# Group-normalized self-attention, then a pairwise-product convolution block, both with residuals

A Trainium2 kernel in raw Bass, and a series of changes to it. Each change is traced through the code, then its result is given.

Each engine runs its own program, and hand-placed semaphores order them. A setup phase scales and transposes the weights and takes the first batch's group statistics; Vector counts its steps on `set_dve`, and the values kept in `mark` tell Pool, ScalarE and PE how far it has come. For each of the `B` batches, ScalarE, Vector and Pool normalize `NCH` = 8 chunks into fp16 high and low parts `xh` and `xl`, through the two-buffer tile `xn`, and PE projects them to queries, keys and values. Attention then runs with row maxima found ahead of time, ScalarE exponentials in `SLOTS` = 4 slots, and sums in the four `acc` banks. The result is normalized again, projected, multiplied pairwise, projected back and added to the residual before the store.

## The inputs

The reference program's inputs, by name, type and shape:

~~~text
x: float32 [4, 256, 64, 64]
L0_conv_Wq: float32 [32, 256]
L0_conv_bq: float32 [32]
L0_conv_Wk: float32 [32, 256]
L0_conv_bk: float32 [32]
L0_conv_Wv: float32 [256, 256]
L0_conv_bv: float32 [256]
L0_conv_gamma: float32 [1]
L1_conv_w1: float32 [32, 256]
L1_conv_b1: float32 [32]
L1_conv_g1: float32 [32]
L1_conv_be1: float32 [32]
L1_conv_m1: float32 [32]
L1_conv_v1: float32 [32]
L1_conv_w2: float32 [256, 528]
L1_conv_b2: float32 [256]
L1_conv_g2: float32 [256]
L1_conv_be2: float32 [256]
L1_conv_m2: float32 [256]
L1_conv_v2: float32 [256]
~~~

## The kernel

This version passes the check below. Parts that the changes do not touch are left out, as marked.

~~~python
from contextlib import ExitStack
import concourse.bass as bass
from concourse import mybir
B, C, HW = 4, 256, 4096
CK = C // 8
MID = 32
PAIRS = MID * (MID + 1) // 2
P = 128
CH = 512
NCH = HW // CH
NT = HW // P
QT = CH // P
H2 = C // P
GROUP = 8
REM = PAIRS - 4 * P
W2C = 4 * P + 96
GN_EPS = 1e-5
BN_EPS = 1e-5
GN_MAX = 182.0
TINY = 1e-30
F16_TOP = 2.0 ** 15
QK_TOP = 2.0 ** 14
M_ROWS = (2.0 ** 14, 2.0 ** 3)
LO = 2.0 ** 11
EXP_SHIFT = 8.0
SLOTS = 4
LEAD = 5
V_BQ, V_BK, V_BV, V_GAMMA, V_B1, V_G1, V_BE1, V_M1, V_V1 = 0, 1, 2, 4, 5, 6, 7, 8, 9
V_B2, V_G2, V_BE2, V_M2, V_V2, V_FROW, V_N = 10, 12, 14, 16, 18, 20, 21
def build(nc, x, wq, wk, wv, w1, w2, vec, ident, gmean, sel, out):
    f32, f16 = mybir.dt.float32, mybir.dt.float16
    ACT = mybir.ActivationFunctionType
    ALU = mybir.AluOpType
    AX = mybir.AxisListType.X
    ds = bass.ds
    ctx = ExitStack()
    with ctx:
        def sb(name, shape, dt):
            return ctx.enter_context(nc.sbuf_tensor(name, shape, dt))
        def sem(name):
            return ctx.enter_context(nc.semaphore(name))
# ... lines 42 to 110 left out
        acc = [ctx.enter_context(nc.psum_tensor(f"acc{i}", [P, CH], f32)) for i in range(QT)]
        sps = [ctx.enter_context(nc.psum_tensor(f"sps{i}", [P, CH], f32)) for i in range(2)]
        tps = [ctx.enter_context(nc.psum_tensor(f"tps{i}", [P, CH], f32)) for i in range(2)]
# ... lines 114 to 158 left out
            def __init__(self, eng, s, base=0):
                self.eng, self.s, self.base, self.n = eng, s, base, 0
            def __call__(self, ins):
                ins.then_inc(self.s, 1)
                self.n += 1
                self.eng.wait_ge(self.s, self.base + self.n)
        AHEAD = 3
        LAST_PIECES = [(t, NCH - 1) for t in range(QT)] + [(QT, NCH - 2), (QT, NCH - 1)]
        FIRST_LAST = (NCH - 1) * LEAD - 1
        NORM_AT = NCH - 4
        SPLITS = NT - QT + 1
        NLOADS = 9
        GN_STEPS = 6
        M_STEPS = 4
        xv = x.rearrange("b (h p) n -> b p h n", p=P)
        ov = out.rearrange("b (h p) n -> b p h n", p=P)
        R_BANK = [acc[1], acc[2], acc[3], tps[0], tps[1]]
        Y_BANK = acc[0]
        Z_BANK = sps
# ... lines 178 to 180 left out
        def h_bank(c, k):
            return acc[2 * (c % 2) + k]
        @block.sync
        def _(sp):
# ... lines 185 to 187 left out
            for c in range(NCH):
                sp.dma_start(xa[:, :, c * CH:(c + 1) * CH], xv[0, :, :, c * CH:(c + 1) * CH]).then_inc(x_in[c], 16)
            def store(b, c):
                sp.wait_ge(res_ok, b * NCH + c + 1)
                sp.dma_start(ov[ds(b, 1), :, :, c * CH:(c + 1) * CH].rearrange("a p h n -> (a p) h n"),
                             og[:, c % 2]).then_inc(og_free[c % 2], 16)
# ... lines 194 to 208 left out
        def _(dve):
            V = nc.vector
            s = Steps(dve, set_dve)
            def col(k, n=1, p=P):
                return sc[0:p, k:k + n]
            def vc(k, n=1, p=P):
                return vs[0:p, k:k + n]
            carried = [0]
            def carry_wait():
                carried[0] = (carried[0] + 1) % 16
                V.memset(spare[:, carried[0]:carried[0] + 1], 0.0)
            counted = [0]
            def first_stats():
                c, h = divmod(counted[0], H2)
                counted[0] += 1
                if h == 0:
                    dve.wait_ge(x_in[c], 16)
                ins = V.bn_stats(bst[0][:, h, c], xa[:, h, c * CH:(c + 1) * CH])
                if counted[0] == H2 * NCH:
                    ins.then_inc(st_ok, 1)
            def s2(ins):
                ins.then_inc(set_dve, 1)
                s.n += 1
                if counted[0] < H2 * NCH:
                    first_stats()
                dve.wait_ge(set_dve, s.n)
            def magnitude(o, v, least, step=s):
                step(V.scalar_tensor_tensor(o, v, -1.0, v, ALU.mult, ALU.max))
                step(V.tensor_scalar(o, o, least, None, ALU.add))
            s(V.memset(gst[96:P, :], 0.0))
            mark["zeros"] = s.n
            dve.wait_ge(w_in, 16 * NLOADS)
            dve.wait_ge(set_pool, 1)
            s(V.tensor_scalar(col(K_W), vc(V_V1), BN_EPS, None, ALU.add))
            s(V.tensor_scalar(col(K_W + 1, 2), vc(V_V2, 2), BN_EPS, None, ALU.add))
# ... lines 244 to 246 left out
            s(V.tensor_reduce(col(K_NK, 1, 96), wkn[:], AX, ALU.add, apply_absolute_value=True))
            magnitude(col(K_U, 2, 96), vc(V_BQ, 2, 96), TINY)
            s(V.tensor_tensor(col(K_NQ, 2, 96), col(K_NQ, 2, 96), col(K_U, 2, 96), ALU.add))
            s(V.tensor_tensor(col(K_PR, 1, 96), col(K_NQ, 1, 96), col(K_NK, 1, 96), ALU.mult))
            mark["bounds"] = s.n
            dve.wait_ge(set_pe, 1)
            s(V.tensor_scalar(esc[:], tps[1][:, 0:1], GN_MAX ** 2 / QK_TOP ** 2, None, ALU.mult))
            s2(V.reciprocal(col(K_C2), esc[:]))
            s2(V.reciprocal(col(K_BB, 1, 96), col(K_NQ, 1, 96)))
            s2(V.scalar_tensor_tensor(col(K_T, 1, 96), col(K_NK, 1, 96), col(K_C2, 1, 96), col(K_BB, 1, 96),
                                     ALU.mult, ALU.mult))
            mark["ratio"] = s.n
            dve.wait_ge(set_pool, 3)
            s2(V.reciprocal(col(K_T, 1, 96), col(K_A, 1, 96)))
            s2(V.tensor_tensor(col(K_BB, 1, 96), col(K_T, 1, 96), col(K_C2, 1, 96), ALU.mult))
            s2(V.tensor_scalar(wqn[:], wqn[:], col(K_A, 1, 96), None, ALU.mult))
            s2(V.tensor_scalar(wkn[:], wkn[:], col(K_BB, 1, 96), None, ALU.mult))
            s2(V.tensor_tensor(bq[:], vc(V_BQ, 1, 96), col(K_A, 1, 96), ALU.mult))
            s2(V.tensor_tensor(bk[:], vc(V_BK, 1, 96), col(K_BB, 1, 96), ALU.mult))
            def moments(n, layer):
                g = Steps(dve, gn_dve, n * GN_STEPS)
                dve.wait_ge(st_ok, n + 1)
                carry_wait()
                for h in range(H2):
                    last = V.bn_aggr(bag[layer][:, h], bst[layer][:, h].rearrange("p c k -> p (c k)"))
                g(last)
                g(V.tensor_tensor(gmq[layer][:], bag[layer][:, :, 0], bag[layer][:, :, 0], ALU.mult))
                g(V.tensor_copy(gin[layer][:, :, 0], bag[layer][:, :, 0]))
                V.tensor_tensor(gin[layer][:, :, 1], bag[layer][:, :, 1], gmq[layer][:], ALU.add).then_inc(gn_in, 1)
            s2(V.tensor_reduce(col(K_RV, 2), wvn, AX, ALU.add, apply_absolute_value=True))
            s2(V.tensor_scalar(col(K_RV, 2), col(K_RV, 2), TINY, GN_MAX / F16_TOP, ALU.add, ALU.mult))
            s2(V.reciprocal(col(K_RW, 2), col(K_RV, 2)))
            for h in range(H2):
                s2(V.tensor_scalar(wvn[:, h], wvn[:, h], col(K_RW + h), None, ALU.mult))
            s2(V.tensor_scalar(vout[:], col(K_RV, 2), vc(V_GAMMA), None, ALU.mult))
            s2(V.tensor_scalar(gbv[:], vc(V_BV, 2), vc(V_GAMMA), None, ALU.mult))
            s2(V.tensor_scalar(mw[:, 4], mw[:, 0], 0.0, col(K_C2), ALU.mult, ALU.add))
            s2(V.tensor_scalar(mw[:, 4], mw[:, 4], EXP_SHIFT, None, ALU.mult))
            mark["scaled_qkv"] = s.n
            s2(V.tensor_reduce(col(K_MX, 2), w2n, AX, ALU.max, apply_absolute_value=True))
            s2(V.tensor_scalar(col(K_MX, 2), col(K_MX, 2), TINY, 2.0 ** -14, ALU.add, ALU.mult))
            s2(V.reciprocal(col(K_U, 2), col(K_MX, 2)))
            for h in range(H2):
                s2(V.tensor_scalar(w2n[:, h], w2n[:, h], col(K_U + h), None, ALU.mult))
# ... lines 291 to 304 left out
            mark["squares"] = s.n
            dve.wait_ge(set_act, 1)
            V.tensor_tensor(wqT[:, 1], acc[0][:, 0:192].rearrange("p (h c) -> p h c", h=2), wqT[:, 0], ALU.subtract)
            V.tensor_tensor(wkT[:, 1], acc[1][:, 0:192].rearrange("p (h c) -> p h c", h=2), wkT[:, 0], ALU.subtract)
            s2(V.tensor_tensor(wvT[:, 1], acc[2][:].rearrange("p (h c) -> p h c", h=2), wvT[:, 0], ALU.subtract))
            mark["weights_qkv"] = s.n
            while counted[0] < H2 * NCH:
                first_stats()
            moments(0, 0)
            dve.wait_ge(set_pe, 4)
            s2(V.tensor_scalar(col(K_T), tps[1][:, 8:9], 1.0 / F16_TOP, None, ALU.mult))
            s2(V.reciprocal(col(K_A2), col(K_T)))
            mark["square"] = s.n
            s2(V.tensor_tensor(col(K_INV2, 2), vc(V_G2, 2), col(K_W + 1, 2), ALU.mult))
            s2(V.tensor_tensor(t2[:], vc(V_B2, 2), vc(V_M2, 2), ALU.subtract))
            s2(V.tensor_tensor(t2[:], t2[:], col(K_INV2, 2), ALU.mult))
            s2(V.tensor_tensor(t2[:], t2[:], vc(V_BE2, 2), ALU.add))
            s2(V.tensor_tensor(col(K_INV2, 2), col(K_INV2, 2), col(K_MX, 2), ALU.mult))
            def variance(n, layer):
                g = Steps(dve, gn_dve, n * GN_STEPS + 3)
                gs, gq, gv = gsb[layer], gmq[layer], gve[layer]
                dve.wait_ge(gn_pe, n + 1)
                g(V.tensor_copy(gs[:].rearrange("p h k -> p (h k)"), Y_BANK[:, 0:4]))
                g(V.tensor_tensor(gq[:], gs[:, :, 0], gs[:, :, 0], ALU.mult))
                g(V.tensor_tensor(gv[:], gs[:, :, 1], gq[:], ALU.subtract))
                V.tensor_scalar(gv[:], gv[:], 0.0, GN_EPS, ALU.max, ALU.add).then_inc(gn_var, 1)
            def bias(n, layer):
                dve.wait_ge(gn_pow, n + 1)
                V.scalar_tensor_tensor(nbias[layer][:], gsb[layer][:, :, 0], -1.0, rstd[layer][:], ALU.mult,
                                       ALU.mult).then_inc(gn_ok, 1)
            def normed(b, c):
                at = slice(c * CH, (c + 1) * CH)
                dve.wait_ge(xl_ok, (b * 2 + 1) * NCH + c + 1)
                for h in range(H2 if c < AHEAD else 1):
                    last = V.tensor_scalar(xn[:, c % 2, h], xs[:, h, at], rstd[1][:, h:h + 1], nbias[1][:, h:h + 1],
                                           ALU.mult, ALU.add)
                last.then_inc(xn_dve, 1)
            def first_low(b, layer):
                dve.wait_ge(xh_ok, b * (2 * NCH) + layer * NCH + 1)
                for h in range(H2):
                    last = V.tensor_tensor(xl[:, h, 0:CH], xn[:, 0, h], xh[:, h, 0:CH], ALU.subtract)
                last.then_inc(xl_ok, 1)
            def query_low(n, c):
                at = slice(c * CH, (c + 1) * CH)
                dve.wait_ge(f_hi, n + 1)
                V.scalar_tensor_tensor(fst[64:96, at], sps[0][64:96, :], bq[64:96], fst[64:96, at],
                                       ALU.add, ALU.subtract).then_inc(f_lo, 1)
            def key_low(n, c):
                at = slice(c * CH, (c + 1) * CH)
                dve.wait_ge(g_hi, n + 1)
                V.scalar_tensor_tensor(gst[32:64, at], sps[1][32:64, :], bk[32:64], gst[32:64, at],
                                       ALU.add, ALU.subtract).then_inc(g_lo, 1)
            def value_low(n, c, k):
                dve.wait_ge(h_hi, 2 * n + k + 1)
                t = c * QT + 2 * k
                V.tensor_tensor(htl[:, t:t + 2], h_bank(c, k)[:].rearrange("p (t c) -> p t c", t=2),
                                hth[:, t:t + 2, 0:C], ALU.subtract).then_inc(h_lo, 1)
            def piece_max(n, tile, c, par):
                dve.wait_ge(t_mm, n + 1)
                V.reduce_max(mx[:, ds(tile, 1), c], tps[par][:], AX).then_inc(t_free, 1)
            def tile_max(n, tile, k):
                dve.wait_ge(t_free, n + 2)
                carry_wait()
                V.tensor_reduce(nm[:, k:k + 1], mx[:, ds(tile, 1)], AX, ALU.max, negate=True).then_inc(nm_ok, 1)
            def finish_block(n, J, half_):
                dve.wait_ge(o_mm, 2 * n + half_ + 1)
                at = ds(J * CH, CH)
                V.scalar_tensor_tensor(xs[:, half_, at], tps[1 - half_][:], vout[:, half_:half_ + 1],
                                       xa[:, half_, at], ALU.mult, ALU.add).then_inc(x1_ok, 1)
            def stats(n, J, half_):
                dve.wait_ge(x1_ok, 2 * n + half_ + 1)
                return V.bn_stats(bst[1][:, half_, ds(J, 1)].rearrange("p a k -> p (a k)"), xs[:, half_, ds(J * CH, CH)])
            def next_stats(b, c, h):
                dve.wait_ge(x_next, 16 * (b * NCH + c + 1))
                return V.bn_stats(bst[0][:, h, ds(c, 1)].rearrange("p a k -> p (a k)"), xa[:, h, ds(c * CH, CH)])
            def divide(b, J):
                n = b * NCH + J
                for j in range(QT):
                    if j + 1 < QT:
                        dve.wait_ge(acc_mm, n * (QT - 1) + j + 1)
                    else:
                        dve.wait_ge(p_free, SLOTS + (n + 1) * NT)
                    V.reciprocal(rinv[:, j:j + 1], acc[j][:, C:C + 1]).then_inc(rinv_ok, 1)
                for j in (2, 3):
                    dve.wait_ge(rinv_ok, n * QT + j + 1)
                    V.tensor_scalar(ot[:, j], acc[j][:, 0:C], rinv[:, j:j + 1], None, ALU.mult).then_inc(ot_dve, 1)
            def group(b, J, q, maxima=True, pending=True, finish=False, closing=False):
                k = J * QT + q
                T = b * (NT * NCH) + J * NT + q * 8
                N = b * (NT * NCH) + (k + LEAD) * 8
                for u in range(8):
                    dve.wait_ge(p32_ok, T + u + 1)
                    V.tensor_tensor(pl[:, u % SLOTS], p32[:, u % SLOTS], ph[:, u % SLOTS],
                                    ALU.subtract).then_inc(pl_ok, 1)
                    if closing and u == 7:
                        divide(b, J)
                    if u == 0 and pending:
                        piece_max(N - 1, k + LEAD - 1, 7, 1)
                        tile_max(N, k + LEAD - 1, (q + LEAD - 1) % QT)
                    if finish and u in (1, 2):
                        if u == 1:
                            dve.wait_ge(bv_ok, b + 1)
                        finish_block(b * NCH + J - 1, J - 1, u - 1)
                    if finish and u in (2, 3):
                        stats(b * NCH + J - 1, J - 1, u - 2)
                    if finish and u in (6, 7):
                        next_stats(b, J - 1, u - 6)
                    if maxima and u:
                        piece_max(N + u - 1, k + LEAD, u - 1, (u - 1) % 2)
            def products(n, g, par):
                rows = P if g < 4 else 96
                dve.wait_ge(sel_mm, 5 * n + g + 1)
                dve.wait_ge(y_ok, n + 1)
                V.tensor_tensor(pb[0:rows, g], ybig[0:rows, par], R_BANK[g][0:rows, :],
                                ALU.mult).then_inc(pb_ok, 1)
            def product_low(n, g):
                dve.wait_ge(qh_ok, 5 * n + g + 1)
                if g < 4:
                    V.scalar_tensor_tensor(ql[g], qh[g], -LO, pb[:, g], ALU.mult,
                                           ALU.add).then_inc(ql_ok, 1)
                else:
                    V.scalar_tensor_tensor(qh[g][64:96, :], qh[g][64:96, :], -LO, pb[64:96, g], ALU.mult,
                                           ALU.add).then_inc(ql_ok, 1)
            def y_low(n, par):
                dve.wait_ge(yh_ok, n + 1)
                V.scalar_tensor_tensor(yst[32:64, par], yst[32:64, par], -LO, ybig[32:64, par], ALU.mult,
                                       ALU.add).then_inc(yl_ok, 1)
            variance(0, 0)
            dve.wait_ge(set_act, 2)
            V.tensor_tensor(w1T[:, 1], acc[3][:, 0:256].rearrange("p (h c) -> p h c", h=2), w1T[:, 0], ALU.subtract)
            V.tensor_tensor(w2T[:, 1, 0:2], sps[0][:].rearrange("p (g c) -> p g c", g=2), w2T[:, 0, 0:2], ALU.subtract)
            V.tensor_tensor(w2T[:, 1, 2:4], sps[1][:].rearrange("p (g c) -> p g c", g=2), w2T[:, 0, 2:4], ALU.subtract)
            s(V.tensor_tensor(w2r[32:64, :], tps[0][32:64, 0:C], w2r[32:64, :], ALU.subtract))
            mark["weights"] = s.n
            bias(0, 0)
            dve.wait_ge(gn_ok, 1)
            for h in range(H2):
                last = V.tensor_scalar(xn[:, 0, h], xa[:, h, 0:CH], rstd[0][:, h:h + 1], nbias[0][:, h:h + 1],
                                       ALU.mult, ALU.add)
            s(last)
            first_low(0, 0)
            dve.wait_ge(set_pool, 4)
            s(V.tensor_tensor(col(K_T), col(K_AA), col(K_AA), ALU.mult))
            s(V.reciprocal(col(K_IA), col(K_T)))
            s(V.tensor_scalar(sc2[:], col(K_INV2, 2), col(K_IA), None, ALU.mult))
            s(V.tensor_scalar(col(K_AA), col(K_AA), LO, None, ALU.mult))
            s(V.tensor_tensor(col(K_T), col(K_INV1), col(K_RS1), ALU.mult))
            s(V.tensor_tensor(s1a[:], col(K_T), col(K_AA), ALU.mult))
            s(V.tensor_tensor(t1a[:], col(K_T1), col(K_AA), ALU.mult))
            with dve.Fori(0, B) as b:
                for c in range(NCH):
                    n = b * NCH + c
                    def early(t, c=c):
                        if c and t < LEAD:
                            i = (c - 1) * LEAD + t
                            piece_max(b * (NT * NCH) + i, t, c - 1, i % 2)
# ... lines 461 to 472 left out
                for i, (t, c) in enumerate(LAST_PIECES):
                    i += FIRST_LAST
                    piece_max(b * (NT * NCH) + i, t, c, i % 2)
                    if (t, c) == (QT - 1, NCH - 1):
                        dve.wait_ge(t_free, b * (NT * NCH) + i + 1 + 2)
                        carry_wait()
                        V.tensor_reduce(nm[:, 0:QT], mx[:, 0:QT], AX, ALU.max, negate=True).then_inc(nm_ok, QT)
                        value_low(b * NCH + NCH - 1, NCH - 1, 0)
                        value_low(b * NCH + NCH - 1, NCH - 1, 1)
# ... lines 482 to 499 left out
                moments(b * 2 + 1, 1)
                variance(b * 2 + 1, 1)
                bias(b * 2 + 1, 1)
                dve.wait_ge(gn_ok, b * 2 + 2)
                normed(b, 0)
                dve.wait_ge(xn_dve, b * NCH + 1)
                first_low(b, 1)
                for c in range(1, AHEAD):
                    normed(b, c)
                y_low(b * NCH, 0)
                products(b * NCH, 0, 0)
                products(b * NCH, 1, 0)
                for c in range(NCH):
# ... lines 513 to 541 left out
        def _(pool):
            nc.gpsimd.memset(exps[:, 0:3], -0.5).then_inc(xl_ok, 2)
            nc.gpsimd.memset(exps[:, 3:4], 0.5).then_inc(t_free, 2)
            nc.gpsimd.memset(mrow[:, 0:1], 0.0).then_inc(p_free, SLOTS)
            nc.gpsimd.memset(mrow[:, 1:2], 0.0).then_inc(ot_act, 2)
            nc.gpsimd.memset(ones[:, 0:P // 4], 1.0).then_inc(ot_dve, 2)
            nc.gpsimd.memset(mrow[:, 2:QT], 0.0).then_inc(m_ok, QT)
            nc.gpsimd.memset(hth[:, :, C:C + 1], 1.0).then_inc(og_free[0], 16)
            nc.gpsimd.memset(ones[:, P // 4:P // 2], 1.0).then_inc(og_free[1], 16)
            nc.gpsimd.memset(carrier[:], 0.0).then_inc(xn_act, 1)
            for i in range(2):
                nc.gpsimd.memset(mw[:, i], M_ROWS[i])
                nc.gpsimd.memset(mw[:, 2 + i], 1 / M_ROWS[i])
            nc.gpsimd.memset(ones[:, P // 2:], 1.0).then_inc(set_pool, 1)
            pool.wait_ge(set_pool, 1)
            pool.wait_ge(set_dve, mark["variances"])
            nc.gpsimd.tensor_tensor(sc[:, K_W:K_W + 3], sc[:, K_W:K_W + 3], exps[:, 0:3],
                                    ALU.pow).then_inc(set_pool, 1)
            pool.wait_ge(set_dve, mark["ratio"])
            nc.gpsimd.tensor_tensor(sc[0:96, K_A:K_A + 1], sc[0:96, K_T:K_T + 1], exps[0:96, 3:4],
                                    ALU.pow).then_inc(set_pool, 1)
            pool.wait_ge(set_dve, mark["square"])
            nc.gpsimd.tensor_tensor(sc[:, K_AA:K_AA + 1], sc[:, K_A2:K_A2 + 1], exps[:, 3:4],
                                    ALU.pow).then_inc(set_pool, 1)
            def power(n, layer):
                pool.wait_ge(gn_var, n)
                nc.gpsimd.tensor_tensor(rstd[layer][:], gve[layer][:], exps[:, 0:2], ALU.pow).then_inc(gn_pow, 1)
            def low(b, layer, c):
                at = slice(c * CH, (c + 1) * CH)
                pool.wait_ge(xh_ok, (b * 2 + layer) * NCH + c + 1)
                pool.wait_ge(xn_dve if layer else xn_act, b * NCH + c + 1)
                for h in range(H2):
                    last = nc.gpsimd.tensor_tensor(xl[:, h, at], xn[:, c % 2, h], xh[:, h, at], ALU.subtract)
                last.then_inc(xl_ok, 1)
            def split_max(n, k, splits):
                pool.wait_ge(nm_ok, n + 1)
                pool.wait_ge(m_ok, n + 1)
                wide = k.stop - k.start
                step = Steps(pool, m_pool, splits * M_STEPS)
                tt = nc.gpsimd.tensor_tensor
                def wt(i):
                    return mw[:, i, 0:wide]
# ... lines 584 to 588 left out
            def residual(b, c):
                pool.wait_ge(z_ok, 2 * (b * NCH + c + 1))
                pool.wait_ge(og_free[c % 2], 16 * (b * (NCH // 2) + c // 2 + 1))
                for h in range(H2):
                    last = nc.gpsimd.tensor_tensor(og[:, c % 2, h], xs[:, h, c * CH:(c + 1) * CH],
                                                   zt[:, c % 2, h], ALU.add)
                last.then_inc(res_ok, 1)
            power(1, 0)
            pool.wait_ge(xl_ok, 3)
            for c in range(1, AHEAD):
                low(0, 0, c)
            with pool.Fori(0, B) as b:
                for c in range(AHEAD, NCH):
                    low(b, 0, c)
                pool.wait_ge(xh_ok, b * (2 * NCH) + NCH)
                pool.wait_ge(xn_act, b * NCH + NCH)
                nc.gpsimd.tensor_tensor(carrier[:], exps[:, 0:1], exps[:, 0:1], ALU.mult)
                for h in range(H2):
# ... lines 607 to 612 left out
                power(b * 2 + 2, 1)
                pool.wait_ge(xl_ok, b * (2 * NCH) + NCH + 3)
                for c in range(1, AHEAD):
                    low(b, 1, c)
# ... lines 617 to 628 left out
        def _(act):
            A = nc.scalar.activation
            act.wait_ge(set_pool, 1)
            act.wait_ge(set_dve, mark["zeros"])
            act.wait_ge(w_in, 16 * NLOADS)
            A(fst[96:P, :], gst[96:P, :], ACT.Identity, bias=vs[96:P, V_FROW:V_FROW + 1])
            act.wait_ge(set_pe, 2)
            A(wqT[:, 0], acc[0][:, 0:192].rearrange("p (h c) -> p h c", h=2), ACT.Copy)
            A(wkT[:, 0], acc[1][:, 0:192].rearrange("p (h c) -> p h c", h=2), ACT.Copy)
            A(wvT[:, 0], acc[2][:].rearrange("p (h c) -> p h c", h=2), ACT.Copy).then_inc(set_act, 1)
            act.wait_ge(set_pe, 3)
            A(w1T[:, 0], acc[3][:, 0:256].rearrange("p (h c) -> p h c", h=2), ACT.Copy)
            A(w2T[:, 0, 0:2], sps[0][:].rearrange("p (g c) -> p g c", g=2), ACT.Copy)
            A(w2T[:, 0, 2:4], sps[1][:].rearrange("p (g c) -> p g c", g=2), ACT.Copy)
            A(w2r[:], tps[0][0:96, 0:C], ACT.Copy).then_inc(set_act, 1)
            act.wait_ge(set_act, 2)
            A(w2T[:, 2], w2T[:, 0], ACT.Copy, scale=1.0 / LO)
            A(w2r[64:96, :], w2r[64:96, :], ACT.Copy, scale=1.0 / LO).then_inc(set_act, 1)
            def high(b, layer, c, h):
                last = A(xh[:, h, c * CH:(c + 1) * CH], (xs if layer else xa)[:, h, c * CH:(c + 1) * CH],
                         ACT.Identity, bias=nbias[layer][:, h:h + 1], scale=rstd[layer][:, h:h + 1])
                if h == H2 - 1:
                    last.then_inc(xh_ok, 1)
            def normed(b, c, h):
                if h == 0:
                    act.wait_ge(xl_ok, b * (2 * NCH) + c + 1)
                last = A(xn[:, c % 2, h], xa[:, h, c * CH:(c + 1) * CH], ACT.Identity,
                         bias=nbias[0][:, h:h + 1], scale=rstd[0][:, h:h + 1])
                if h == H2 - 1:
                    last.then_inc(xn_act, 1)
            def norm(b, c):
                for h in range(H2):
                    high(b, 0, c, h)
                for h in range(H2):
                    normed(b, c, h)
            def project_high(n, c):
                at = slice(c * CH, (c + 1) * CH)
                act.wait_ge(f_mm, n + 1)
                A(fst[0:96, at], sps[0][0:96, :], ACT.Identity, bias=bq[:]).then_inc(f_hi, 1)
                act.wait_ge(g_mm, n + 1)
                A(gst[0:96, at], sps[1][0:96, :], ACT.Identity, bias=bk[:]).then_inc(g_hi, 1)
                for k in range(2):
                    act.wait_ge(h_mm, 2 * n + k + 1)
                    t = c * QT + 2 * k
                    A(hth[:, t:t + 2, 0:C], h_bank(c, k)[:].rearrange("p (t c) -> p t c", t=2),
                      ACT.Copy).then_inc(h_hi, 1)
            def divide(b, J):
                for j in (0, 1):
                    act.wait_ge(rinv_ok, (b * NCH + J) * QT + j + 1)
                    A(ot[:, j], acc[j][:, 0:C], ACT.Copy, scale=rinv[:, j:j + 1]).then_inc(ot_act, 1)
            def group(b, J, q, rows=True, finish=False):
                k = J * QT + q
                T = b * (NT * NCH) + J * NT + q * 8
                for u in range(8):
                    act.wait_ge(s_mm, T + u + 1)
                    act.wait_ge(p_free, T + u + 1)
                    A(ph[:, u % SLOTS], sps[u % 2][:], ACT.Exp, scale=esc[:]).then_inc(ph_ok, 1)
                    A(p32[:, u % SLOTS], sps[u % 2][:], ACT.Exp, scale=esc[:]).then_inc(p32_ok, 1)
                    if finish and u == 1:
                        divide(b, J - 1)
                    if rows and u == 4:
                        act.wait_ge(m_mm, b * NT + k + LEAD)
                        A(gst[96:98, ds((k + LEAD - 1) * P, P)], tps[0][96:98, 0:P], ACT.Copy).then_inc(m_ok, 1)
            def y_out(n, par):
                act.wait_ge(y_mm, n + 1)
                A(ybig[:, par], Y_BANK[:], ACT.Relu, bias=t1a[:], scale=s1a[:]).then_inc(y_ok, 1)
            def y_high(n, par):
                act.wait_ge(y_ok, n + 1)
                A(yst[:, par], ybig[0:64, par], ACT.Copy, scale=1.0 / LO).then_inc(yh_ok, 1)
            def z_out(n, c):
                for h in range(H2):
                    act.wait_ge(z_mm, 2 * n + h + 1)
                    if c >= 2:
                        act.wait_ge(res_ok, n - 1)
                    A(zt[:, c % 2, h], Z_BANK[h][:], ACT.Relu, bias=t2[:, h:h + 1],
                      scale=sc2[:, h:h + 1]).then_inc(z_ok, 1)
            def product_high(n, g):
                rows = P if g < 4 else 96
                act.wait_ge(pb_ok, 5 * n + g + 1)
                A(qh[g][0:rows, :], pb[0:rows, g], ACT.Copy, scale=1.0 / LO).then_inc(qh_ok, 1)
            act.wait_ge(gn_ok, 1)
            for h in range(H2):
                high(0, 0, 0, h)
            for c in range(1, AHEAD):
                norm(0, c)
            with act.Fori(0, B) as b:
                for c in range(NCH):
                    if c + AHEAD < NCH:
                        norm(b, c + AHEAD)
                    project_high(b * NCH + c, c)
                act.wait_ge(m_mm, b * NT + QT)
                A(gst[96:98, 0:CH], tps[0][96:98, :], ACT.Copy).then_inc(m_ok, QT)
                group(b, 0, 0)
                with act.Fori(0, NCH - 2) as J:
                    for q in (1, 2, 3):
                        group(b, J, q)
                    group(b, J + 1, 0, finish=True)
# ... lines 726 to 730 left out
                divide(b, NCH - 1)
                act.wait_ge(gn_ok, 2 * b + 2)
                for c in range(AHEAD - 1):
                    for h in range(H2):
# ... lines 735 to 740 left out
                for c in range(NCH):
# ... lines 742 to 751 left out
                    if c + AHEAD < NCH:
                        act.wait_ge(xl_ok, (b * 2 + 1) * NCH + c + AHEAD + 1)
                        A(xn[:, (c + AHEAD) % 2, 1], xs[:, 1, (c + AHEAD) * CH:(c + AHEAD + 1) * CH], ACT.Identity,
                          bias=nbias[1][:, 1:2], scale=rstd[1][:, 1:2])
                        high(b, 1, c + AHEAD, 0)
                    if c == NORM_AT + 1:
                        act.wait_ge(gn_ok, 2 * b + 3)
                        high(b + 1, 0, 0, 0)
                        high(b + 1, 0, 0, 1)
# ... lines 761 to 774 left out
        @block.tensor
        def _(pe):
            mm = nc.tensor.matmul
            pe.wait_ge(w_in, 16 * NLOADS)
            pe.wait_ge(set_pool, 1)
            pe.wait_ge(set_dve, mark["bounds"])
            mm(tps[1][:, 0:1], ones[0:CK, :], sc[0:CK, K_PR:K_PR + 1], start=True, stop=True).then_inc(set_pe, 1)
            tr = nc.tensor.transpose
            pe.wait_ge(set_dve, mark["scaled_qkv"])
            for i in range(H2):
                at = slice(i * P, (i + 1) * P)
                tr(acc[0][:, i * 96:(i + 1) * 96], wqn[:, at], idn[0:96, 0:96])
                tr(acc[1][:, i * 96:(i + 1) * 96], wkn[:, at], idn[0:96, 0:96])
                for o in range(H2):
                    last = tr(acc[2][:, i * C + o * P:i * C + (o + 1) * P], wvn[:, o, at], idn[:])
            last.then_inc(set_pe, 1)
            pe.wait_ge(set_dve, mark["scaled"])
            for i in range(H2):
                at = slice(i * P, (i + 1) * P)
                tr(acc[3][:, at], w1n[:, at], idn[:])
                for g in range(4):
                    tr(sps[g // 2][:, (g % 2) * C + i * P:(g % 2) * C + (i + 1) * P],
                       w2n[:, i, g * P:(g + 1) * P], idn[:])
                last = tr(tps[0][0:96, i * P:(i + 1) * P], w2n[:, i, 4 * P:W2C], idn[:])
            last.then_inc(set_pe, 1)
            pe.wait_ge(set_dve, mark["squares"])
            mm(tps[1][:, 8:9], ones[0:MID, :], sc[0:MID, K_YB:K_YB + 1], start=True, stop=True).then_inc(set_pe, 1)
            pe.wait_ge(set_dve, mark["weights_qkv"])
            def three(out, wT, at, cols):
                for i in range(H2):
                    for w, v in ((0, xh), (0, xl), (1, xh)):
                        last = mm(out, wT[:, w, i, cols], v[:, i, at], start=(i == 0 and w == 0 and v is xh),
                                  stop=(i == H2 - 1 and w == 1))
                return last
            def moments(n, layer):
                pe.wait_ge(gn_in, n + 1)
                mm(Y_BANK[:, 0:4], gm[:], gin[layer][:].rearrange("p h k -> p (h k)"), start=True,
                   stop=True).then_inc(gn_pe, 1)
            def queries(b, c):
                n = b * NCH + c
                pe.wait_ge(xl_ok, b * (2 * NCH) + c + 3)
                if c:
                    pe.wait_ge(f_lo, n)
                three(sps[0][0:96, :], wqT, slice(c * CH, (c + 1) * CH), slice(0, 96)).then_inc(f_mm, 1)
            def keys(b, c):
                n = b * NCH + c
                if c:
                    pe.wait_ge(g_lo, n)
                three(sps[1][0:96, :], wkT, slice(c * CH, (c + 1) * CH), slice(0, 96)).then_inc(g_mm, 1)
            def values(b, c, k):
                n = b * NCH + c
                if c >= 2:
                    pe.wait_ge(h_lo, 2 * (n - 2) + k + 1)
                for e in range(2):
                    t = (c * QT + 2 * k + e) * P
                    for i in range(H2):
                        for w, v in ((0, xh), (1, xh), (0, xl)):
                            last = mm(h_bank(c, k)[:, e * C:(e + 1) * C], v[:, i, t:t + P], wvT[:, w, i],
                                      start=(i == 0 and w == 0 and v is xh), stop=(i == H2 - 1 and v is xl))
                last.then_inc(h_mm, 1)
            def piece(n, tile, c, par):
                pe.wait_ge(t_free, n + 1)
                mm(tps[par][:], gst[0:96, ds(tile * P, P)], fst[0:96, c * CH:(c + 1) * CH], start=True,
                   stop=True).then_inc(t_mm, 1)
            def scores(T, tile, J, par, first=False):
                if not first:
                    pe.wait_ge(p32_ok, T - 1)
                mm(sps[par][:], fst[:, tile * P:(tile + 1) * P], gst[:, ds(J * CH, CH)], start=True,
                   stop=True).then_inc(s_mm, 1)
            def transposed(n, h):
                pe.wait_ge(ot_act, 2 * (n + 2))
                pe.wait_ge(ot_dve, 2 * (n + 2))
                for j in range(QT):
                    last = tr(tps[1 - h][:, j * P:(j + 1) * P], ot[:, j, h * P:(h + 1) * P], idn[:])
                last.then_inc(o_mm, 1)
            def group(b, J, q, maxima=True, rows=True, finish=False, end=False):
                k = J * QT + q
                T = b * (NT * NCH) + J * NT + q * 8
                N = b * (NT * NCH) + (k + LEAD) * 8
                for u in range(8):
                    t = q * 8 + u
                    if t + 2 < NT:
                        scores(T + u + 2, t + 2, J, u % 2)
                    elif not end:
                        if t + 2 == NT:
                            pe.wait_ge(m_ok, b * NT + (J + 2) * QT + QT)
                        scores(T + u + 2, t + 2 - NT, J + 1, u % 2)
                    if rows and u == 4:
                        tile = k + LEAD - 1
                        if maxima:
                            pe.wait_ge(t_free, N + u + 1)
                        pe.wait_ge(m_rows, b * NT + tile + 1)
                        mm(tps[0][:, 0:P], mrow[:, (q + LEAD - 1) % QT], idh[:], start=True,
                           stop=True).then_inc(m_mm, 1)
                    if finish and u in (1, 2):
                        n = b * NCH + J - 1
                        if maxima:
                            pe.wait_ge(t_free, N + u + 1)
                        transposed(n, u - 1)
                    slot = u % SLOTS
                    pe.wait_ge(ph_ok, T + u + 1)
                    for j in range(QT):
                        if t == 0:
                            pe.wait_ge(ot_act if j < 2 else ot_dve, (b * NCH + J) * 2 + j % 2 + 1)
                        w = ph[:, slot, j * P:(j + 1) * P]
                        mm(acc[j][:, 0:C + 1], w, hth[:, t], start=(t == 0), stop=False)
                        mm(acc[j][:, 0:C], w, htl[:, t], start=False, stop=False)
                    if rows and u == 4:
                        pe.wait_ge(m_ok, b * NT + tile + 1 + QT)
                    if finish and u in (1, 2):
                        pe.wait_ge(x1_ok, 2 * n + u)
                    if maxima:
                        piece(N + u, k + LEAD, u, u % 2)
                    pe.wait_ge(pl_ok, T + u + 1)
                    for j in range(QT):
                        last = mm(acc[j][:, 0:C + 1], pl[:, slot, j * P:(j + 1) * P], hth[:, t], start=False,
                                  stop=(t == NT - 1))
                        if t == NT - 1 and j + 1 < QT:
                            last.then_inc(acc_mm, 1)
                    last.then_inc(p_free, 1)
            def project_y(b, c):
                n = b * NCH + c
                pe.wait_ge(xl_ok, b * (2 * NCH) + NCH + c + 3)
                pe.wait_ge(y_ok, n)
                three(Y_BANK[:], w1T, slice(c * CH, (c + 1) * CH), slice(0, P)).then_inc(y_mm, 1)
            def project_first_y(b):
                pe.wait_ge(xh_ok, b * (2 * NCH) + NCH + 1)
                for i in range(H2):
                    for w in range(2):
                        mm(Y_BANK[:], w1T[:, w, i], xh[:, i, 0:CH], start=(i == 0 and w == 0), stop=False)
                pe.wait_ge(xl_ok, b * (2 * NCH) + NCH + 3)
                mm(Y_BANK[:], w1T[:, 0, 0], xl[:, 0, 0:CH], start=False, stop=False)
                mm(Y_BANK[:], w1T[:, 0, 1], xl[:, 1, 0:CH], start=False, stop=True).then_inc(y_mm, 1)
            def select(par, g):
                cols = slice(g * P, min((g + 1) * P, W2C))
                rows = P if g < 4 else 96
                mm(R_BANK[g][0:rows, :], selh[:, cols], yst[:, par], start=True, stop=True).then_inc(sel_mm, 1)
# ... lines 912 to 916 left out
                    def early(t, c=c):
                        if c and t < LEAD:
                            if t == 0:
                                pe.wait_ge(f_lo, b * NCH + c)
                                pe.wait_ge(g_lo, b * NCH + c)
                            if t == QT and c == 1:
                                pe.wait_ge(g_lo, b * NCH + 2)
                            i = (c - 1) * LEAD + t
                            piece(b * (NT * NCH) + i, t, c - 1, i % 2)
# ... lines 926 to 1013 left out
def kernel(x, L0_conv_Wq, L0_conv_bq, L0_conv_Wk, L0_conv_bk, L0_conv_Wv, L0_conv_bv, L0_conv_gamma,
# ... lines 1015 to 1021 left out
    def column(i, c):
        lo, hi = sorted((c, (c + i) % MID))
        return base[hi - lo] + lo
# ... lines 1025 to 1040 left out
    for k, v in ((V_BQ, L0_conv_bq), (V_BK, L0_conv_bk)):
        vec[:96, k] = np.tile(np.asarray(v), 3)
    vec[:, V_GAMMA] = np.asarray(L0_conv_gamma)[0]
    for k, v in ((V_B1, L1_conv_b1), (V_G1, L1_conv_g1), (V_BE1, L1_conv_be1), (V_M1, L1_conv_m1),
                 (V_V1, L1_conv_v1)):
        vec[:, k] = np.tile(np.asarray(v), 4)
# ... lines 1047 to 1050 left out
    arrays = {
        "x": np.ascontiguousarray(np.asarray(x).reshape(B, C, HW)),
        "wq": np.tile(np.asarray(L0_conv_Wq), (3, 1)),
        "wk": np.tile(np.asarray(L0_conv_Wk), (3, 1)),
        "wv": np.ascontiguousarray(np.asarray(L0_conv_Wv).reshape(H2, P, C).transpose(1, 0, 2)),
        "w1": np.tile(np.asarray(L1_conv_w1), (4, 1)),
# ... lines 1057 to 1063 left out
    args = [nc.dram_tensor(k, a.shape, mybir.dt.from_np(a.dtype), kind="ExternalInput").ap()
            for k, a in arrays.items()]
    args.append(nc.dram_tensor("out", (B, C, HW), mybir.dt.float32, kind="ExternalOutput").ap())
# ... lines 1067 to 1070 left out
~~~

## The check

Each version is built for the chip and then run in the instruction-level simulator with its race detector on. The run must end, and the outputs must be finite and agree with the reference within bounds. A version can fail by a data race (a PSUM bank conflict among them), a semaphore race, a deadlock, NaN or inf, wrong values, a read of memory that it has not written, or a refusal by the build. The simulator fills memory that was never written with NaN and refuses most reads of bytes that still belong to an earlier tile.

## Change 1, to the kernel above

~~~diff
--- before.py
+++ after.py
@@ -251,18 +251,18 @@
             mark["bounds"] = s.n
             dve.wait_ge(set_pe, 1)
             s(V.tensor_scalar(esc[:], tps[1][:, 0:1], GN_MAX ** 2 / QK_TOP ** 2, None, ALU.mult))
-            s2(V.reciprocal(col(K_C2), esc[:]))
-            s2(V.reciprocal(col(K_BB, 1, 96), col(K_NQ, 1, 96)))
-            s2(V.scalar_tensor_tensor(col(K_T, 1, 96), col(K_NK, 1, 96), col(K_C2, 1, 96), col(K_BB, 1, 96),
+            s(V.reciprocal(col(K_C2), esc[:]))
+            s(V.reciprocal(col(K_BB, 1, 96), col(K_NQ, 1, 96)))
+            s(V.scalar_tensor_tensor(col(K_T, 1, 96), col(K_NK, 1, 96), col(K_C2, 1, 96), col(K_BB, 1, 96),
                                      ALU.mult, ALU.mult))
             mark["ratio"] = s.n
             dve.wait_ge(set_pool, 3)
-            s2(V.reciprocal(col(K_T, 1, 96), col(K_A, 1, 96)))
-            s2(V.tensor_tensor(col(K_BB, 1, 96), col(K_T, 1, 96), col(K_C2, 1, 96), ALU.mult))
-            s2(V.tensor_scalar(wqn[:], wqn[:], col(K_A, 1, 96), None, ALU.mult))
-            s2(V.tensor_scalar(wkn[:], wkn[:], col(K_BB, 1, 96), None, ALU.mult))
-            s2(V.tensor_tensor(bq[:], vc(V_BQ, 1, 96), col(K_A, 1, 96), ALU.mult))
-            s2(V.tensor_tensor(bk[:], vc(V_BK, 1, 96), col(K_BB, 1, 96), ALU.mult))
+            s(V.reciprocal(col(K_T, 1, 96), col(K_A, 1, 96)))
+            s(V.tensor_tensor(col(K_BB, 1, 96), col(K_T, 1, 96), col(K_C2, 1, 96), ALU.mult))
+            s(V.tensor_scalar(wqn[:], wqn[:], col(K_A, 1, 96), None, ALU.mult))
+            s(V.tensor_scalar(wkn[:], wkn[:], col(K_BB, 1, 96), None, ALU.mult))
+            s(V.tensor_tensor(bq[:], vc(V_BQ, 1, 96), col(K_A, 1, 96), ALU.mult))
+            s(V.tensor_tensor(bk[:], vc(V_BK, 1, 96), col(K_BB, 1, 96), ALU.mult))
             def moments(n, layer):
                 g = Steps(dve, gn_dve, n * GN_STEPS)
                 dve.wait_ge(st_ok, n + 1)
@@ -273,15 +273,15 @@
                 g(V.tensor_tensor(gmq[layer][:], bag[layer][:, :, 0], bag[layer][:, :, 0], ALU.mult))
                 g(V.tensor_copy(gin[layer][:, :, 0], bag[layer][:, :, 0]))
                 V.tensor_tensor(gin[layer][:, :, 1], bag[layer][:, :, 1], gmq[layer][:], ALU.add).then_inc(gn_in, 1)
-            s2(V.tensor_reduce(col(K_RV, 2), wvn, AX, ALU.add, apply_absolute_value=True))
-            s2(V.tensor_scalar(col(K_RV, 2), col(K_RV, 2), TINY, GN_MAX / F16_TOP, ALU.add, ALU.mult))
-            s2(V.reciprocal(col(K_RW, 2), col(K_RV, 2)))
+            s(V.tensor_reduce(col(K_RV, 2), wvn, AX, ALU.add, apply_absolute_value=True))
+            s(V.tensor_scalar(col(K_RV, 2), col(K_RV, 2), TINY, GN_MAX / F16_TOP, ALU.add, ALU.mult))
+            s(V.reciprocal(col(K_RW, 2), col(K_RV, 2)))
             for h in range(H2):
-                s2(V.tensor_scalar(wvn[:, h], wvn[:, h], col(K_RW + h), None, ALU.mult))
-            s2(V.tensor_scalar(vout[:], col(K_RV, 2), vc(V_GAMMA), None, ALU.mult))
-            s2(V.tensor_scalar(gbv[:], vc(V_BV, 2), vc(V_GAMMA), None, ALU.mult))
-            s2(V.tensor_scalar(mw[:, 4], mw[:, 0], 0.0, col(K_C2), ALU.mult, ALU.add))
-            s2(V.tensor_scalar(mw[:, 4], mw[:, 4], EXP_SHIFT, None, ALU.mult))
+                s(V.tensor_scalar(wvn[:, h], wvn[:, h], col(K_RW + h), None, ALU.mult))
+            s(V.tensor_scalar(vout[:], col(K_RV, 2), vc(V_GAMMA), None, ALU.mult))
+            s(V.tensor_scalar(gbv[:], vc(V_BV, 2), vc(V_GAMMA), None, ALU.mult))
+            s(V.tensor_scalar(mw[:, 4], mw[:, 0], 0.0, col(K_C2), ALU.mult, ALU.add))
+            s(V.tensor_scalar(mw[:, 4], mw[:, 4], EXP_SHIFT, None, ALU.mult))
             mark["scaled_qkv"] = s.n
             s2(V.tensor_reduce(col(K_MX, 2), w2n, AX, ALU.max, apply_absolute_value=True))
             s2(V.tensor_scalar(col(K_MX, 2), col(K_MX, 2), TINY, 2.0 ** -14, ALU.add, ALU.mult))
@@ -308,9 +308,6 @@
             V.tensor_tensor(wkT[:, 1], acc[1][:, 0:192].rearrange("p (h c) -> p h c", h=2), wkT[:, 0], ALU.subtract)
             s2(V.tensor_tensor(wvT[:, 1], acc[2][:].rearrange("p (h c) -> p h c", h=2), wvT[:, 0], ALU.subtract))
             mark["weights_qkv"] = s.n
-            while counted[0] < H2 * NCH:
-                first_stats()
-            moments(0, 0)
             dve.wait_ge(set_pe, 4)
             s2(V.tensor_scalar(col(K_T), tps[1][:, 8:9], 1.0 / F16_TOP, None, ALU.mult))
             s2(V.reciprocal(col(K_A2), col(K_T)))
@@ -320,6 +317,9 @@
             s2(V.tensor_tensor(t2[:], t2[:], col(K_INV2, 2), ALU.mult))
             s2(V.tensor_tensor(t2[:], t2[:], vc(V_BE2, 2), ALU.add))
             s2(V.tensor_tensor(col(K_INV2, 2), col(K_INV2, 2), col(K_MX, 2), ALU.mult))
+            while counted[0] < H2 * NCH:
+                first_stats()
+            moments(0, 0)
             def variance(n, layer):
                 g = Steps(dve, gn_dve, n * GN_STEPS + 3)
                 gs, gq, gv = gsb[layer], gmq[layer], gve[layer]
~~~

This change replaces `s2` by `s` for the steps up to `mark["scaled_qkv"]`, so no `first_stats` call goes between them, and moves the remaining `first_stats` calls and `moments(0, 0)` behind the `K_INV2` steps. Two things are to be checked: whether every `set_dve` mark still counts the steps its waiters need, and whether all `first_stats` calls are issued before `moments(0, 0)` waits on `st_ok`.

`s` is `Steps(dve, set_dve)` with `base` 0: a call raises `set_dve` by 1, adds 1 to `n` and waits for that value. `s2` raises the same semaphore, adds 1 to the same `s.n` and waits for the same value; it only puts a `first_stats()` call in front of the wait. The diff keeps every step and their order. So `mark["ratio"]`, `mark["scaled_qkv"]`, `mark["weights_qkv"]` and `mark["square"]` keep their numbers and stand behind the same counted steps.

`counted[0]` has to reach `H2 * NCH` = 16, and the sixteenth call raises `st_ok`. The loop `while counted[0] < H2 * NCH:` still stands directly in front of `moments(0, 0)`. However many calls the remaining `s2` steps make, the rest are issued before `moments` waits for `st_ok` at 1.

The moved block now follows `dve.wait_ge(set_pe, 4)`. PE's fourth increment needs `mark["squares"]`, which Vector has raised by then, and PE asks for `gn_in` only in `moments`, behind that increment. No circle forms.

Verdict: it passes the check.

Result: the version passed the check.

## Change 2, on top of change 1

~~~diff
--- before.py
+++ after.py
@@ -667,6 +667,7 @@
                 A(fst[0:96, at], sps[0][0:96, :], ACT.Identity, bias=bq[:]).then_inc(f_hi, 1)
                 act.wait_ge(g_mm, n + 1)
                 A(gst[0:96, at], sps[1][0:96, :], ACT.Identity, bias=bk[:]).then_inc(g_hi, 1)
+            def value_high(n, c):
                 for k in range(2):
                     act.wait_ge(h_mm, 2 * n + k + 1)
                     t = c * QT + 2 * k
@@ -713,9 +714,14 @@
                 norm(0, c)
             with act.Fori(0, B) as b:
                 for c in range(NCH):
+                    project_high(b * NCH + c, c)
                     if c + AHEAD < NCH:
-                        norm(b, c + AHEAD)
-                    project_high(b * NCH + c, c)
+                        for h in range(H2):
+                            high(b, 0, c + AHEAD, h)
+                    value_high(b * NCH + c, c)
+                    if c + AHEAD < NCH:
+                        for h in range(H2):
+                            normed(b, c + AHEAD, h)
                 act.wait_ge(m_mm, b * NT + QT)
                 A(gst[96:98, 0:CH], tps[0][96:98, :], ACT.Copy).then_inc(m_ok, QT)
                 group(b, 0, 0)
~~~

This change splits `value_high` from `project_high` and makes ScalarE run `project_high`, the next chunk's `high`, `value_high` and that chunk's `normed` in this order. Two things are to be checked: whether `f_mm`, `g_mm` and `h_mm` for chunk c can arrive without the later `high` and `normed`, and whether `xh_ok`, `xn_act` and `h_hi` still count the writes their waiters read.

In the first batch `queries(b, c)` waits for `xl_ok` at c + 3, which from chunk 1 on stands for `low` of chunk c; that `low` needs `xh_ok` and `xn_act` at c + 1. Chunks 0 to 2 are normalized before `act.Fori`. A chunk c from 3 on is normalized in pass c - 3, so both its `high` and its `normed` are ahead of `project_high` for chunk c - 2 and of every later wait. The two `high` calls now standing between the `g_mm` and `h_mm` waits contain no wait. `normed` for chunk c + 3 waits for `xl_ok` at c + 4, that is `low` of chunk c + 1, whose inputs were issued in an earlier pass or before the loop.

`high` raises `xh_ok` only at `h == H2 - 1`, `normed` raises `xn_act` likewise, and both loops run over `H2`, so each chunk still adds 1 to each. `low` waits for both, so an earlier `xh_ok` releases nothing alone. `value_high` is called once per pass and raises `h_hi` twice, each time on its own write to `hth`, matching `2 * n + k + 1` in `value_low`.

Verdict: it passes the check.

Result: the version passed the check.

## Change 3, on top of change 1

~~~diff
--- before.py
+++ after.py
@@ -667,6 +667,7 @@
                 A(fst[0:96, at], sps[0][0:96, :], ACT.Identity, bias=bq[:]).then_inc(f_hi, 1)
                 act.wait_ge(g_mm, n + 1)
                 A(gst[0:96, at], sps[1][0:96, :], ACT.Identity, bias=bk[:]).then_inc(g_hi, 1)
+            def value_high(n, c):
                 for k in range(2):
                     act.wait_ge(h_mm, 2 * n + k + 1)
                     t = c * QT + 2 * k
@@ -707,9 +708,7 @@
                 act.wait_ge(pb_ok, 5 * n + g + 1)
                 A(qh[g][0:rows, :], pb[0:rows, g], ACT.Copy, scale=1.0 / LO).then_inc(qh_ok, 1)
             act.wait_ge(gn_ok, 1)
-            for h in range(H2):
-                high(0, 0, 0, h)
-            for c in range(1, AHEAD):
+            for c in range(AHEAD):
                 norm(0, c)
             with act.Fori(0, B) as b:
                 for c in range(NCH):
~~~

This change puts the tail of `project_high` under a new function `value_high` and makes ScalarE run `norm(0, 0)` in place of the two `high` calls for chunk 0. Two things are to be checked: whether ScalarE still writes `hth` and raises `h_hi` for every chunk, and whether `xn[:, 0]` has ordered writers with `xn_act` counting each chunk once.

The line `def value_high(n, c):` takes the loop over k out of `project_high`, and the ScalarE loop still calls only `project_high(b * NCH + c, c)`. The writes `A(hth[:, t:t + 2, 0:C], ...)` and their `h_hi` increments therefore run for no chunk, and Vector's `value_low` would wait for `h_hi` at 1 without end. That fault lies inside the batch loop.

Before the loop, `xn[:, 0]` has two writers. Vector's `bias(0, 0)` raises `gn_ok` to 1, and Vector then writes `xn[:, 0, h]`. ScalarE waits for the same `gn_ok` at 1, runs the two `high` calls, and in `normed(0, 0, 0)` waits for `xl_ok` at 1. Pool's `exps` memset has already given 2, so that wait says nothing about Vector. `gn_ok` covers Vector only through `bias`, one instruction short of the write.

ScalarE's write to `xn` is unordered against Vector's. It is met ahead of the missing `h_hi`, and ahead of the surplus count in `xn_act`, now 1 + 8 = 9 against 8, because `low(0, 0, 1)` needs `xh_ok` at 2, behind this write.

Verdict: it fails with a data race.

Result: the version failed with a data race.

~~~text
RaceCondition: Single-core race (core 0)
WRITE(xn) without proper synchronization with prior op WRITE(xn) which is DVE instruction #91, but this WRITE is only synchronized with DVE instructions through #90.
Prior Instruction I-426 : DVE TensorScalarPtr wait:S[gn_ok]>=1 out=[dt.float32@xn_set:[[2048, 128], [1, 512]]] in=[dt.float32@xa_set:[[8192, 128], [1, 512]], dt.float32@rstd0_set:[[2, 128], [1, 1]], dt.float32@nbias0_set:[[2, 128], [1, 1]]] op0=AluOpType.mult reverse0=False op1=AluOpType.add reverse1=False apply_transpose=False is_tensor_scalar_addr=False is_scalar_tensor_tensor=False is_tensor_tensor_scan=False negate_second_output=False 
[cut]
~~~

## Change 4, on top of change 2

~~~diff
--- before.py
+++ after.py
@@ -441,7 +441,8 @@
             for h in range(H2):
                 last = V.tensor_scalar(xn[:, 0, h], xa[:, h, 0:CH], rstd[0][:, h:h + 1], nbias[0][:, h:h + 1],
                                        ALU.mult, ALU.add)
-            s(last)
+            last.then_inc(xn_act, 1)
+            dve.wait_ge(xn_act, 1)
             first_low(0, 0)
             dve.wait_ge(set_pool, 4)
             s(V.tensor_tensor(col(K_T), col(K_AA), col(K_AA), ALU.mult))
~~~

This change makes the Vector write of chunk 0 into `xn[:, 0]` increment `xn_act` and wait for 1 there, instead of counting on `set_dve`. Two things are to be checked: whether `xn_act` can reach 1 only through that Vector write before `first_low` reads `xn[:, 0]`, and whether the total of `xn_act` increments matches the thresholds in `low`.

Pool still issues `nc.gpsimd.memset(carrier[:], 0.0).then_inc(xn_act, 1)` in its opening block, behind no wait. It alone brings `xn_act` to 1, long before Vector gets to `xn[:, 0]`. So `dve.wait_ge(xn_act, 1)` passes without the Vector write. The next wait, `xh_ok` at 1 in `first_low`, is raised by ScalarE's `high`, which needs only `gn_ok` from `bias(0, 0)`, the step before the write. Nothing orders the write of `xn[:, 0, h]` before the read in `first_low`: a data race on `xn`.

The Trainium skill's VectorE page denies that the pipeline drain makes a same-engine read after a write safe. It also measured that one Vector operation in between removes the staleness, and each half has one here, so for this read the check may be stricter than a chip.

The total is a second fault: 1 from Pool, 1 from Vector and 7 from `normed` give 9 against 8. `low(0, 0, 1)` could pass at 2 without `normed(0, 1)`. It is met later, because Pool first waits for `xl_ok` at 3, which `first_low` raises.

Verdict: it fails with a data race.

Result: the version failed with a data race.

~~~text
RaceCondition: Single-core race (core 0)
READ(xn) without proper synchronization with prior op WRITE(xn) which is DVE instruction #91, but this READ is only synchronized with DVE instructions through #90.
Prior Instruction I-426 : DVE TensorScalarPtr wait:S[gn_ok]>=1 out=[dt.float32@xn_set:[[2048, 128], [1, 512]]] in=[dt.float32@xa_set:[[8192, 128], [1, 512]], dt.float32@rstd0_set:[[2, 128], [1, 1]], dt.float32@nbias0_set:[[2, 128], [1, 1]]] op0=AluOpType.mult reverse0=False op1=AluOpType.add reverse1=False apply_transpose=False is_tensor_scalar_addr=False is_scalar_tensor_tensor=False is_tensor_tensor_scan=False negate_second_output=False 
[cut]
~~~

## Change 5, on top of change 1

~~~diff
--- before.py
+++ after.py
@@ -667,6 +667,7 @@
                 A(fst[0:96, at], sps[0][0:96, :], ACT.Identity, bias=bq[:]).then_inc(f_hi, 1)
                 act.wait_ge(g_mm, n + 1)
                 A(gst[0:96, at], sps[1][0:96, :], ACT.Identity, bias=bk[:]).then_inc(g_hi, 1)
+            def value_high(n, c):
                 for k in range(2):
                     act.wait_ge(h_mm, 2 * n + k + 1)
                     t = c * QT + 2 * k
@@ -713,9 +714,12 @@
                 norm(0, c)
             with act.Fori(0, B) as b:
                 for c in range(NCH):
-                    if c + AHEAD < NCH:
+                    if c and c + AHEAD < NCH:
                         norm(b, c + AHEAD)
                     project_high(b * NCH + c, c)
+                    value_high(b * NCH + c, c)
+                    if c == 0:
+                        norm(b, AHEAD)
                 act.wait_ge(m_mm, b * NT + QT)
                 A(gst[96:98, 0:CH], tps[0][96:98, :], ACT.Copy).then_inc(m_ok, QT)
                 group(b, 0, 0)
~~~

This change splits `value_high` from `project_high` and makes ScalarE run `norm(b, AHEAD)` after chunk 0's projections instead of before them. Two things are to be checked: whether `f_mm`, `g_mm` and `h_mm` for chunk 0 can arrive without `norm(b, AHEAD)`, and whether every `norm` still precedes the waits on `xh_ok` and `xn_act` that later chunks depend on.

`queries` for chunk 0 of the first batch waits for `xl_ok` at 3: 2 from the `exps` memset and 1 from `first_low`. `keys` and `values` for chunk 0 add no `g_lo` or `h_lo` wait, since those stand under `if c:` and `if c >= 2:`. All three read `xh` and `xl` of chunk 0. `norm(0, 1)` and `norm(0, 2)` ran before `act.Fori`, so even the work of chunks 1 and 2 has its inputs. Nothing that raises `f_mm`, `g_mm` or `h_mm` for chunk 0 needs chunk 3.

`norm(b, 3)` now ends pass 0, and passes 1 to 4 start with `norm` for chunks 4 to 7. The order 3, 4, 5, 6, 7 is kept with one call each, so chunk c still brings `xh_ok` and `xn_act` to c + 1. Chunk 3 is first needed by `normed` for chunk 5 in pass 2, two passes later. Its `normed` waits for `xl_ok` at 4, that is `low(0, 0, 1)`, the last reader of `xn[:, 1]`, whose inputs precede the loop. `value_high` is called in every pass, so `h_hi` gets its two increments per chunk.

Verdict: it passes the check.

Result: the version passed the check.
